# A change to a kernel

A Trainium2 kernel in raw Bass. Each change is traced through the code before it is run; then its result is given, and at the end why.

## The inputs

The reference program's inputs, by name, type and shape:

~~~text
x: float32 [8, 112, 256]
ctx_1024: float32 [8, 375, 256]
g_xattn: float32 [2]
g_ffn: float32 [2]
L0_xattn_Wq: float32 [256, 256]
L0_xattn_Wkv: float32 [256, 512]
L0_xattn_Wp: float32 [256, 256]
L0_xattn_bp: float32 [256]
L0_xattn_ln_g: float32 [16]
L0_xattn_ln_b: float32 [16]
L0_ffn_weight: float32 [256, 256]
L0_ffn_aux_weight1: float32 [256, 256]
L0_ffn_aux_weight2: float32 [256, 256]
L0_ffn_bias: float32 [256]
L1_xattn_Wq1: float32 [256, 512]
L1_xattn_Wk1: float32 [256, 512]
L1_xattn_Wv1: float32 [256, 512]
L1_xattn_Wk2: float32 [256, 512]
L1_xattn_Wv2: float32 [256, 512]
L1_xattn_Wo: float32 [512, 256]
L1_xattn_bo: float32 [256]
L1_ffn_gate_w: float32 [8, 256]
L1_ffn_gate_up_proj: float32 [8, 2048, 256]
L1_ffn_down_proj: float32 [8, 256, 1024]
~~~

## The kernel

This version passes the check below. Parts that the changes do not touch are left out, as marked.

~~~python
import itertools
import numpy as np
import concourse.bass as bass
from concourse import mybir
from contextlib import ExitStack
F = mybir.dt.float32
FR = mybir.dt.float32r
I32 = mybir.dt.int32
U32 = mybir.dt.uint32
BF = mybir.dt.bfloat16
ALU = mybir.AluOpType
ACT = mybir.ActivationFunctionType
AX = mybir.AxisListType
NB, NQ, NC, D = 8, 112, 375, 256
H0, H1 = 16, 8
NT = NB * NQ
NE, NI = 8, 1024
# ... lines 18 to 20 left out
ROW = D + 2
# ... lines 22 to 37 left out
    def wait_ge(self, sem, value):
        if self.met[-1].get(sem.name, 0) < value:
            self.eng.wait_ge(sem, value)
            self.met[-1][sem.name] = value
# ... lines 42 to 48 left out
NPAIR = NB * H1 // 2
# ... lines 50 to 57 left out
    if stage in ("wo", "f2"):
        return "res", i[0] % NB, 2 if stage == "f2" else 1 if i[0] < NB else 3
    if stage in ("kp", "v"):
# ... lines 61 to 84 left out
TAIL0 = ((27.84, 'ob'), (31.17, 'obT'), (31.05, 'aw'), (33.66, 'awT'), (33.1, 'aT'), (45.62, 'wo'),
        (48.03, 'res', 1), (58.73, 'stats', 1), (66.45, 'norm', 1), (71.61, 'xt', 1), (72.05, 'xtc', 1),
        (75.81, 'f2'), (76.42, 'res', 2), (77.78, 'rtanh'), (79.41, 'radd'), (79.57, 'stats', 2), (82.4, 'norm', 2),
        (84.41, 'xt', 2), (84.42, 'xtc', 2))
FFW = ((0.19, 'ff0'), (-2.27, 'ff0c'), (9.88, 'ff1'), (12.11, 'ff1c'), (20.84, 'ff2'), (24.55, 'ff2c'))
PAIRS2 = ((0.39, 'S', 0), (1.04, 'S', 1), (1.21, 'sc', 0), (3.15, 'sc', 1), (6.6, 'T', 0), (9.43, 'T', 1),
        (13.86, 'V', 0), (14.09, 'V', 1))
PAIR_LAST = ((-5.35, 'S', 0), (-3.05, 'S', 1), (3.54, 'S', 2), (3.51, 'T', 0), (10.15, 'S', 3), (8.04, 'T', 1),
        (11.69, 'V', 0), (10.39, 'T', 2), (14.23, 'V', 1), (16.4, 'T', 3), (20.16, 'V', 2), (21.4, 'V', 3))
# ... lines 94 to 105 left out
TAIL1 = ((9.3, 'aT'), (13.03, 'wo'), (13.96, 'res', 3), (14.45, 'stats', 3), (16.56, 'norm', 3), (21.37, 'xt', 3),
        (19.79, 'xtc', 3), (22.95, 'rt0'), (21.87, 'rt1'), (21.87, 'rt2'), (23.72, 'rt3'), (26.3, 'rt4'),
        (29.8, 'rt5'))
TAIL_NEXT = ((5.07, 'aT'), (10.7, 'wo'), (10.29, 'res', 3), (19.58, 'stats', 3), (21.51, 'norm', 3),
        (27.33, 'xt', 3), (23.26, 'xtc', 3), (28.97, 'rt0'), (27.38, 'rt1'), (28.73, 'rt2'), (29.81, 'rt3'),
        (45.06, 'rt4'), (54.9, 'rt5'))
TAIL_LAST = ((0.6, 'rv'), (3.94, 'rb'), (3.44, 'rbc'), (6.05, 'aT'), (12.14, 'wo'), (11.96, 'res', 3),
        (12.99, 'stats', 3), (15.67, 'norm', 3), (32.66, 'xtc', 3), (36.67, 'rt1'), (39.15, 'rt2'), (61.25, 'rt3'),
# ... lines 114 to 123 stand in the diff
        (60.48, 'split', 4), (151.52, 'split', 5))
WEIGHTS = ((2.33, 'wkv', 0), (26.73, 'wkv', 1), (148.95, 'w2', 0), (149.57, 'w2', 1), (164.61, 'w1', 0),
        (202.89, 'w1', 1), (129.19, 'wx', 0), (156.11, 'wx', 1))
ROOTED = ((1, 0),)
RC, RP = 6, 4
WARM = {("kp", 0, 1, 0): 36, ("spk", 0, 2): 24, ("rt4", NB - 1): 14, ("xin", 0): 62,
        ("up", 0, 0): 10}
WARM_BANK = {("up", 0, 0): 5}
def attention_order():
    order, timed = Order(), []
    TQ, TP, TL = 5.5, 6.4, 4.4
    T1 = TQ * NQUAD + 4
    def at(time, *entry):
        timed.append((time, len(timed), entry))
    for d, stage, *i in FIRST:
        at(d, stage, *i)
    for b in range(3, NB):
        at(14.0 + 0.1 * b, "stats0", b)
    for b in range(NB):
        t = 4 * TQ * b
        for d, stage, *i in (PREP if b >= 2 else ()) + (VALUES if b >= 2 else VALUES_1 if b else ()) + TAIL0:
            at(t + d, stage, b, *i)
    for d, stage in FFW:
        at(d, stage)
    for q in range(NQUAD):
        for d, stage in QUAD:
            at(TQ * q + d, stage, q)
    pair_at = [T1 + TP * p if p < NPAIR - 4 else T1 + TP * (NPAIR - 4) + TL * (p - NPAIR + 4) for p in range(NPAIR)]
    for b in range(NB):
        for d, stage, *i in PREP1 if b else FIRST1:
            at(pair_at[4 * max(b - 1, 0)] + d, stage, b, *i)
        for d, stage, *i in ODD if b % 2 else EVEN if b else EVEN_FIRST:
            at(pair_at[4 * max(b - 1, 0)] + d, stage, b if b % 2 else b // 2, *i)
    for p, (n, f) in enumerate(PAIRED):
        last = n == 2 * NB - 1
        for d, stage, odd in () if last else PAIRS2:
            if odd == p % 2:
                at(pair_at[p - odd] + d, stage, n, f)
        if f == H1 // 2 - 1:
            for d, stage, *i in TAIL_LAST if last else TAIL_NEXT if n == 2 * NB - 2 else TAIL1:
                at(pair_at[p] + d, stage, n if stage in ("rv", "rb", "rbc", "aT", "wo") else n - NB, *i)
    for d, stage, f in PAIR_LAST:
        at(pair_at[NPAIR - 4] + d, stage, 2 * NB - 1, f)
    at(T1 + 5, "rconst")
    at(pair_at[NPAIR - 4], "tok")
    for d, stage, k in WEIGHTS:
# ... lines 170 to 181 stand in the diff
    for entry in listed[:cut] + list(ENDING):
        order.put(*entry)
    return order
def expert_order():
    order = Order()
    put = order.put
    for x in range(2):
# ... lines 189 to 202 left out
    for i in range(len(units) + 2):
        if i < len(units):
            x, dc = units[i]
            put("up", x, dc)
            if dc == 0 and x:
                put("split", x, 5)
# ... lines 209 to 234 left out
def build(nc, A, out):
    ctx = ExitStack()
    with ctx:
# ... lines 238 to 240 left out
        def s(name):
            if name not in sems:
                sems[name] = ctx.enter_context(nc.semaphore("s_" + name))
            return sems[name]
# ... lines 245 to 252 left out
        ps = ctx.enter_context(nc.psum_tensor("ps", [128, 8, 512], F))
        ident = sb("ident", [128, 128])
        X = sb("X", [NQ, NB, D])
        XN = sb("XN", [NQ, NB, ROW])
# ... lines 257 to 262 left out
        tg = sb("tg", [128, 4])
# ... lines 264 to 292 left out
        WOG = tile("WO", 128, 4, D + NE)
        WO, WG = WOG[:, :, 0:D], WOG[:, :, D:D + NE]
# ... lines 295 to 298 left out
        XT = XTf[:, :].rearrange("p (a b) -> p a b", a=2)
# ... lines 300 to 304 left out
        GC = sb("GC", [128, 2, NE])
        bo = sb("bo", [128, 2])
        left = sb("left", [NQ, 2, NE])
        dev = sb("dev", [NQ, 1])
        logit = sb("logit", [NQ, NE])
        bias = sb("bias", [NQ, 3, D])
        PF = sb("P", [128, 5120])
        WoT = PF[:, 0:1024].rearrange("p (k n) -> p k n", k=2)
        P = PF[0:NQ, 0:2048].rearrange("p (a b) -> p a b", a=4)
        PT = PF[:, 2048:4736].rearrange("p (a b) -> p a b", a=6)
# ... lines 315 to 329 left out
        rT, ob, aw, aT = S2[:, 512:960], S2[:, 512:960], S2[0:NQ, 1024:1536], S2[:, 1536:1984]
        FT, FC = (S2[:, o:o + 512].rearrange("p (a b) -> p a b", a=2) for o in (2048, 2560))
        tt = sb("tt", [NQ, 2, D])
# ... lines 333 to 384 left out
        o_ = order.n
# ... lines 386 to 393 left out
        def bank(*entry):
            return 5 + bank_use[entry][0]
        def bank_sem(*entry):
            return s(f"bank{bank_use[entry][0]}")
        def emptied(*entries):
            values = {}
            for entry in entries:
                k, n = bank_use[entry]
                values[k] = max(values.get(k, 0), n)
            return [(s(f"bank{k}"), v) for k, v in values.items()]
# ... lines 404 to 444 left out
        def tensor_attention(e, w):
            def take(*entry):
                k, n = bank_use[entry]
                if n > 1:
                    w.wait_ge(s(f"bank{k}"), n - 1)
                return 5 + k
            for stage, *i in order.entries:
# ... lines 452 to 472 left out
                        for sem_, v in emptied(("xt", b, 0)):
# ... lines 474 to 624 left out
                elif stage == "S":
# ... lines 626 to 636 left out
                    for sem_, v in emptied(*products):
# ... lines 638 to 664 left out
                elif stage == "V":
# ... lines 666 to 669 left out
                    if f == 0:
# ... lines 671 to 674 left out
                        for sem_, v in emptied(*(("v1", b, j) for j in range(4))):
# ... lines 676 to 684 left out
                elif stage == "rb":
# ... lines 686 to 692 left out
                    t.then_inc(s("rb"), 1)
                elif stage == "obT":
                    b, = i
                    bk = take(stage, b)
# ... lines 697 to 700 left out
                elif stage == "awT":
                    n, = i
                    bk = take(stage, n)
                    for sem_, v in emptied(("obT", n)):
# ... lines 705 to 709 left out
                elif stage == "wo":
                    n, = i
                    bk = take(stage, n)
                    nt, W = (2, Wp) if n < NB else (4, WO)
                    w.wait_ge(s("in_Wp" if n < NB else "in_WO"), 16)
                    if n < NB:
                        for sem_, v in emptied(("awT", n)):
                            w.wait_ge(sem_, v)
                    else:
                        w.wait_ge(s("aT1"), n - NB + 1)
                    if NB <= n < LAST_A:
                        w.wait_ge(s("ws"), 6)
                    for g in range(nt):
                        if NB <= n < LAST_A:
# ... lines 724 to 730 stand in the diff
                        else:
                            t = e.matmul(ps[0:NQ, bk, 0:256], aT[:, g * NQ:(g + 1) * NQ], W[:, g, :],
                                         start=(g == 0), stop=(g == nt - 1))
                    t.then_inc(s("wo"), 1)
                elif stage == "rg":
                    bk = take(stage)
                    w.wait_ge(s("in_GW"), 16)
                    w.wait_ge(s("pool0"), MH_SET)
                    for k in range(2):
                        t = e.matmul(ps[:, bk, 0:NE], mhalf[:, 0:1].to_broadcast([128, 128]), GW[:, k, :],
# ... lines 741 to 766 stand in the diff
                    bk = take(stage, b)
                    for sem_, v in emptied(("ff2",), ("xt", b, 1)):
                        w.wait_ge(sem_, v)
                    for k in range(2):
                        t = e.matmul(ps[0:NQ, bk, 0:256], XT[:, k, b * NQ:(b + 1) * NQ], FW[0][:, k, :],
                                     start=(k == 0), stop=(k == 1))
                    t.then_inc(s("f2"), 1)
                elif stage == "rt0":
                    b, = i
                    bk = take(stage, b)
                    w.wait_ge(s("in_GW"), 16)
                    for sem_, v in emptied(("xt", b, 3)):
                        w.wait_ge(sem_, v)
                    for k in range(2):
                        t = e.matmul(ps[0:NQ, bk, 0:8], XT[:, k, b * NQ:(b + 1) * NQ], GW[:, k, :],
                                     start=(k == 0), stop=(k == 1))
                    t.then_inc(s("rt0"), 1)
                elif stage == "rt4":
                    b, = i
                    bk = take(stage, b)
# ... lines 787 to 790 left out
                    t.then_inc(s("rt4"), 1)
        def tensor_experts(e, w):
            w.wait_ge(s("prob"), 2 * NPAIR)
            w.wait_ge(s("pt_act"), NPAIR)
            w.wait_ge(s("pt_dve"), NPAIR)
            w.wait_ge(s("aT1"), NB)
            for sem_, v in emptied(*bank_use):
                w.wait_ge(sem_, v)
            count = {}
            for stage, *i in moe.entries:
# ... lines 801 to 834 left out
                elif stage == "down":
# ... lines 836 to 841 left out
                    for dc, t_ in parts:
# ... lines 843 to 849 left out
                        for c2 in range(2):
                            o, wo = c2 * 256 + t_ * 128, 4096 + (2 * dc + c2) * 256
# ... lines 852 to 1014 left out
        def vector_attention(e, w):
            for stage, *i in order.entries:
# ... lines 1017 to 1040 left out
                elif stage == "wx":
                    n, high, low = cross_weights(*i)
# ... lines 1043 to 1048 left out
                elif stage in ("wkv", "w2", "w1"):
                    W, high, low, n = weights_split(stage, *i)
# ... lines 1051 to 1078 left out
                elif stage == "ksc":
# ... lines 1080 to 1093 left out
                    e.tensor_tensor(out_, kraw[:, p, :].rearrange("p (h d) -> p h d", d=16),
                                    sr[:, p, :].unsqueeze(2).to_broadcast([125, 32, 16]), ALU.mult).then_inc(s("ksc"), 1)
# ... lines 1096 to 1105 left out
                elif stage == "k1c":
# ... lines 1107 to 1111 left out
                    w.wait_ge(s("k1a"), o_("k1", b, f))
                    e.tensor_tensor(KK[buf][:, 2 * f + 1, NQ:487], ps[:, bk, 0:NC], f_(KK[buf][:, 2 * f, NQ:487]),
                                    ALU.subtract).then_inc(bank_sem("k1", b, f), 1)
                elif stage == "k1xc":
                    g, h = i
                    fs = slice(2 * h, 2 * h + 2)
                    w.wait_ge(s("k1xa"), o_("k1xc", g, h))
                    e.tensor_tensor(token_keys(0, 1)[:, fs, :], product_of("k1x", g, h, 0), f_(token_keys(0, 0)[:, fs, :]),
                                    ALU.subtract).then_inc(bank_sem("k1x", g, h), 1)
                elif stage == "q1c":
                    g, h = i
                    fs = slice(2 * h, 2 * h + 2)
                    w.wait_ge(s("q1a"), o_("q1c", g, h))
                    e.scalar_tensor_tensor(QL[0][:, 1, fs, :], product_of("q1", g, h, 0), 0.125, f_(QL[0][:, 0, fs, :]),
                                           ALU.mult, ALU.subtract).then_inc(bank_sem("q1", g, h), 1)
# ... lines 1127 to 1147 left out
                elif stage == "rv":
                    w.wait_ge(s("prob"), 2 * NPAIR)
                    e.reciprocal(rd[:, 0:8], rsum_last[:, :]).then_inc(s("rd"), 1)
                    w.wait_ge(s("rd"), NB + 1)
                    w.wait_ge(s("wo"), LAST_A)
                    e.tensor_copy(rinv_last, rd[:, 0:8].unsqueeze(2).to_broadcast([NQ, 8, 64])).then_inc(
                        s("rinv_last"), 1)
                elif stage == "aT" and NB <= i[0] < LAST_A:
                    n, = i
                    w.wait_ge(s("wo"), n)
                    w.wait_ge(s("aT1a"), n - NB + 1)
                    e.tensor_tensor(aTs[1], ps[:, 4, 0:4 * NQ], f_(aTs[0]), ALU.subtract).then_inc(s("aT1"), 1)
                elif stage == "aT" and i[0] == LAST_A:
                    n, = i
                    w.wait_ge(s("wo"), n)
                    w.wait_ge(s("av"), scores_of(n))
                    for sem_, v in emptied(("rb", n)):
                        w.wait_ge(sem_, v)
                    e.tensor_tensor(aT[:, :], ps[:, 4, 0:4 * NQ], rT, ALU.mult).then_inc(s("aT1"), 1)
                elif stage == "T":
# ... lines 1168 to 1174 left out
                elif stage == "aw":
# ... lines 1176 to 1179 left out
                    pv = ps[0:NQ, bank("obT", b), :].rearrange("p (h d) -> p h d", d=32)
                    e.reciprocal(rd[:, :].unsqueeze(2), pv[:, :, 16:17]).then_inc(s("rd"), 1)
                    w.wait_ge(s("rd"), b + 1)
                    e.tensor_tensor(aw[:, 0:256].rearrange("p (h d) -> p h d", d=16), pv[:, :, 0:16],
                                    rd[:, :].unsqueeze(2).to_broadcast([NQ, 16, 16]),
                                    ALU.mult).then_inc(bank_sem("obT", b), 1)
                elif stage == "res":
                    b, r = i
                    src = ("f2", b) if r == 2 else ("wo", b if r == 1 else NB + b)
# ... lines 1189 to 1202 stand in the diff
                        e.scalar_tensor_tensor(X[:, b, :], tt[:, b % 2, :], tg[0:NQ, gi:gi + 1], X[:, b, :],
                                               ALU.mult, ALU.add).then_inc(s("radd"), 1)
                elif stage == "rgc":
                    w.wait_ge(s("rfold"), 1)
# ... lines 1207 to 1224 stand in the diff
                    b, = i
                    w.wait_ge(s("rtanh"), b + 1)
                    e.scalar_tensor_tensor(X[:, b, :], tt[:, b % 2, :], tg[0:NQ, 2:3], X[:, b, :],
                                           ALU.mult, ALU.add).then_inc(s("radd"), 1)
                elif stage == "low":
                    split_low(e, w, *i)
                elif stage in ("rt1", "rt2", "rt3", "rt5"):
# ... lines 1232 to 1234 left out
        def product_of(stage, g, h, z):
            return ps[:, bank(stage, g, h), 0:448].rearrange("p (f z n) -> p f z n", f=2, z=2)[:, :, z, :]
# ... lines 1237 to 1239 left out
        def query_shift(e, w, b):
            qn = heads(KN[b % 2][0:NQ, 3, :])
            w.wait_ge(s("ksc"), o_("ksc", b, 0))
# ... lines 1243 to 1245 left out
            e.tensor_tensor(qn[:, :, 0:16], qn[:, :, 0:16], Bt.rearrange("p (h d) -> p h d", d=16),
                            ALU.add).then_inc(s("qaff"), 1)
# ... lines 1248 to 1254 left out
        def inverse_roots(e, w, k, part):
# ... lines 1256 to 1258 left out
            w.wait_ge(s("kss"), o_("kss", *ROOTED[k - 1]) if k else 2)
            w.wait_ge(s("dve0"), Q_SET)
            if k:
                w.wait_ge(s("ksc"), o_("ksc", 0, part.start))
                w.wait_ge(s("roots"), 11 * k)
            e.tensor_scalar(v, both, 1.0 / 16, EPS, ALU.mult, ALU.add).then_inc(s("roots"), 1)
            w.wait_ge(s("roots"), 11 * k + 1)
            e.tensor_scalar(y.bitcast(I32), v.bitcast(I32), -0.5, 1597463007.0, ALU.mult, ALU.add).then_inc(s("roots"), 1)
            e.tensor_scalar(half, v, -0.5, None, ALU.mult)
            n = 11 * k + 2
            for _ in range(3):
                w.wait_ge(s("roots"), n)
                e.tensor_tensor(t, y, y, ALU.mult).then_inc(s("roots"), 1)
                w.wait_ge(s("roots"), n + 1)
                e.tensor_tensor(t, t, half, ALU.mult).then_inc(s("roots"), 1)
                w.wait_ge(s("roots"), n + 2)
                e.scalar_tensor_tensor(y, t, 1.5, y, ALU.add, ALU.mult).then_inc(s("roots"), 1)
# ... lines 1276 to 1289 left out
        def keys_copy(e, w, b, j):
            w.wait_ge(s("spk"), o_("spk", b, j))
# ... lines 1292 to 1295 left out
            src = ps[:, bank("spk", b, j), 0:500].rearrange("p (g n) -> p g n", g=4)
            if j == 2:
                t = e.activation(dst, src, ACT.Copy)
            else:
                t = e.tensor_copy(dst, src)
            t.then_inc(bank_sem("spk", b, j), 1)
        def pt_copy(e, w, n, f, z):
# ... lines 1303 to 1309 left out
            dst, src = PT[0:125, 2 * (p % 3) + z, 0:wd], ps[0:125, turned_bank(n, f) + z, 0:wd]
            if z == 0:
                e.activation(dst, src, ACT.Copy).then_inc(s("pt_act"), 1)
            else:
                e.tensor_copy(dst, src).then_inc(s("pt_dve"), 1)
        def vector_route(e, w, stage, b):
            c = RC * b
            if stage == "rt1" and b == NB - 1:
                for sem_, v in emptied(("wo", LAST_A)):
# ... lines 1319 to 1321 left out
                e.max_index(ix[:, b, :], m8[:, b, :], logit[:, :]).then_inc(s("left"), 1)
                e.tensor_tensor(gates[:, b, 3:4], m8[:, b, 1:2], m8[:, b, 0:1], ALU.subtract).then_inc(s("left"), 1)
            elif stage == "rt1":
                bk = bank("rt0", b)
                w.wait_ge(s("rt0"), b + 1)
                e.max(m8[:, b, :], ps[0:NQ, bk, 0:8]).then_inc(s("rmax"), 1)
                w.wait_ge(s("rmax"), b + 1)
# ... lines 1329 to 1335 stand in the diff
                w.wait_ge(s("rconst"), 4)
                e.tensor_tensor(hot[:, b, :, :], ix[:, b, 0:2].unsqueeze(2).to_broadcast([NQ, 2, NE]), number[:, :, :],
                                ALU.is_equal).then_inc(s("rchain"), 1)
                w.wait_ge(s("rchain"), c + 1)
                e.tensor_tensor(chosen[:, b, :], hot[:, b, 0, :], hot[:, b, 1, :], ALU.add).then_inc(s("rchain"), 1)
            elif stage == "rt3":
                ex, one, inv = (gates[:, b, k:k + 1] for k in range(3))
                w.wait_ge(s("rexp"), b + 1)
                e.tensor_scalar(one, ex, 1.0, None, ALU.add).then_inc(s("rchain"), 1)
# ... lines 1345 to 1347 left out
                e.tensor_scalar(XN[:, b, D:D + 1], inv, tg[0:NQ, 3:4], None, ALU.mult).then_inc(s("rchain"), 1)
                e.scalar_tensor_tensor(XN2[b][:, D:D + 1], ex, inv, tg[0:NQ, 3:4], ALU.mult,
                                       ALU.mult).then_inc(s("rchain"), 1)
            else:
                k, j, bk = b % 2, 1 - b % 2, bank("rt4", b)
                w.wait_ge(s("rt4"), b + 1)
                if b == 0:
                    w.wait_ge(s("rconst"), 5)
                else:
                    for sem_, v in emptied(("rt4", b - 1)):
                        w.wait_ge(sem_, v)
                w.wait_ge(s("rchain"), c + 1)
                e.tensor_tensor(place_[:, b, :], ps[0:NQ, bk, 0:8], base_[:, k, :], ALU.add).then_inc(s("rplace"), 1)
                e.tensor_tensor(base_[:, j, :], ps[0:NQ, bk, 8:16], base_[:, k, :],
                                ALU.add).then_inc(bank_sem("rt4", b), 1)
                w.wait_ge(s("rplace"), RP * b + 1)
                e.tensor_tensor(at_hot[:, b, :, :], hot[:, b, :, :],
                                place_[:, b, :].unsqueeze(1).to_broadcast([NQ, 2, NE]), ALU.mult).then_inc(s("rplace"), 1)
                w.wait_ge(s("rplace"), RP * b + 2)
                e.tensor_reduce(pos_f[:, b, :], at_hot[:, b, :, :], AX.X, ALU.add).then_inc(s("rplace"), 1)
                w.wait_ge(s("rplace"), RP * b + 3)
                e.tensor_copy(pos[:, b, :], pos_f[:, b, :]).then_inc(s("rplace"), 1)
        def vector_experts(e, w):
            w.wait_ge(s("rt4"), NB)
            for sem_, v in emptied(("rt4", NB - 1)):
# ... lines 1373 to 1376 left out
            e.tensor_reduce(gates[:, 0, 3:4], place_[:, 0, :], AX.X, ALU.max).then_inc(s("cnt0"), 1)
            w.wait_ge(s("cnt0"), 3)
            e.tensor_copy(cnt[:, NE:NE + 1], gates[:, 0, 3:4]).then_inc(s("cnt"), 1)
            e.tensor_reduce(fold[:, :], ident[:, :].rearrange("p (g t) -> p t g", g=4), AX.X, ALU.add).then_inc(s("cnt0"), 1)
# ... lines 1381 to 1384 left out
            for stage, *i in moe.entries:
# ... lines 1386 to 1396 left out
                elif stage == "up":
# ... lines 1398 to 1401 left out
                    e.tensor_tensor(H32[:, n % 2, :], SG[:, n % 2, :], ps[:, PAIRS[u % 3][1], :],
                                    ALU.mult).then_inc(s(f"pair{u % 3}"), 1)
# ... lines 1404 to 1409 left out
                elif stage == "down" and i[1] == 3:
# ... lines 1411 to 1415 left out
                    e.tensor_scalar(YS[:, k, :], ps[:, 5, 0:256], weight(x, 0), None, ALU.mult).then_inc(s("yc0"), 1)
                    if x == NE - 1:
                        w.wait_ge(s("down"), 8 * NE)
                        w.wait_ge(s(f"y{k + 1}"), 16 * (x // 2))
                        e.tensor_scalar(YS[:, k + 1, :], ps[:, 6, 0:256], weight(x, 1), None,
                                        ALU.mult).then_inc(s("yc1"), 1)
                elif stage == "over":
                    x, = i
                    with e.If(count[x] > 256):
# ... lines 1425 to 1427 left out
                        e.tensor_tensor(H_, G_, small_banks(x)[1], ALU.mult).then_inc(s("over_dve"), 1)
# ... lines 1429 to 1455 left out
        def vector_tile(e, w, k):
# ... lines 1457 to 1459 left out
            for q in range(2):
                w.wait_ge(pe, 8 * k + 3 + 2 * q)
                w.wait_ge(act, 6 * k + 2 + q)
                e.tensor_tensor(HS[:, q * 512:(q + 1) * 512], SG[:, q, :], ps[:, 2 * q + 1, :], ALU.mult).then_inc(dve, 1)
# ... lines 1464 to 1474 left out
        def scalar_start(e, w):
            e.dma_start(CT[:, :, 0:375], A["ctxT"].rearrange("(k p) n -> p k n", p=128)[:, :, 0:375]).then_inc(s("in_ct0"), 16)
            e.dma_start(Wq0[:, :, :], A["L0_xattn_Wq"].rearrange("(k p) n -> p k n", p=128)).then_inc(s("in_Wq"), 16)
            e.dma_start(G, A["lng16"].partition_broadcast(NQ)).then_inc(s("in_gb"), 16)
            e.dma_start(Bt, A["lnb16"].partition_broadcast(NQ)).then_inc(s("in_gb"), 16)
            e.dma_start(gt[:, 0:2], A["g_xattn"].partition_broadcast(128)).then_inc(s("in_gates"), 16)
            e.dma_start(gt[:, 2:4], A["g_ffn"].partition_broadcast(128)).then_inc(s("in_gates"), 16)
            w.wait_ge(s("pool0"), MH_SET)
            e.activation(tg[:, 0:1], mhalf[:, 0:1], ACT.Tanh).then_inc(s("act0"), 1)
            w.wait_ge(s("act0"), 1)
            w.wait_ge(s("in_gates"), 32)
            e.activation(tg[:, :], gt[:, :], ACT.Tanh).then_inc(s("act0"), 1)
        def scalar_attention(e, w):
            for stage, *i in order.entries:
                if stage == "xtc":
                    b, r = i
                    if (b, r) == (NB - 1, 3):
                        w.wait_ge(s("norm"), o_("norm", b, r))
                    else:
                        w.wait_ge(s("xt"), o_("xt", b, r))
                        e.activation(XT[:, :, b * NQ:(b + 1) * NQ],
                                     ps[:, bank("xt", b, r), 0:2 * NQ].rearrange("p (k n) -> p k n", k=2),
                                     ACT.Copy).then_inc(bank_sem("xt", b, r), 1)
# ... lines 1498 to 1504 stand in the diff
                    buf = CS[b % 2]
                    w.wait_ge(s("in_ct2"), 16)
                    w.wait_ge(s("pool0"), PAD_SET)
                    if stage == "cs" and b >= SPLIT_FROM + 2 or stage == "cs1" and b < 2:
                        last = b - 2 if stage == "cs" else NB - 2 + b
                        for p in range(2):
                            w.wait_ge(s("kp"), o_("kq", last, p))
                            w.wait_ge(s("v"), o_("vc", last, p))
                    elif stage == "cs1":
                        for f in range(4):
                            w.wait_ge(s("k1"), o_("k1", b - 2, f))
                            w.wait_ge(s("v1"), o_("v1", b - 2, f))
                    e.activation(buf[:, 0, :, 0:NC], CT[:, :, b * NC:(b + 1) * NC], ACT.Copy).then_inc(s("csa"), 1)
                elif stage == "xs1":
                    g, = i
                    for sem_, v in emptied(("xt", 2 * g, 2), ("xt", 2 * g + 1, 2)):
                        w.wait_ge(sem_, v)
                    if g:
                        w.wait_ge(s("v1"), o_("v1", 2 * g - 1, 0))
                        w.wait_ge(s("k1x"), o_("k1x", g - 1, 1))
                        w.wait_ge(s("q1"), o_("q1", g - 1, 1))
                    else:
                        context_products_done(w)
                    e.activation(XS[0], XT[:, :, 2 * g * NQ:(2 * g + 2) * NQ], ACT.Copy).then_inc(s("xsa"), 1)
# ... lines 1529 to 1532 left out
                elif stage == "w1" and i[0]:
                    w.wait_ge(s("in_WO"), 16)
                    w.wait_ge(s("wo"), NB)
# ... lines 1536 to 1539 left out
                elif stage in ("wkv", "w2", "w1"):
                    k, = i
                    W, high, _, _ = weights_split(stage, k)
                    if stage == "wkv":
                        w.wait_ge(s("dve0"), KV_SET)
                        for b, p in itertools.product(range(SPLIT_FROM), range(2)):
                            w.wait_ge(s("v" if k else "kp"), o_("vc" if k else "kq", b, p))
# ... lines 1547 to 1553 left out
                elif stage == "kq":
                    b, p = i
                    w.wait_ge(s("kp"), o_("kq", b, p))
                    if b:
                        w.wait_ge(s("kss"), o_("kss", b - 1, p))
                        w.wait_ge(s("ksc"), o_("ksc", b - 1, p))
                    e.activation(sq[:, p, :], ps[0:125, bank("kp", b, p, 0), :], ACT.Square).then_inc(s("sq"), 1)
                    e.activation(kraw[:, p, :], ps[0:125, bank("kp", b, p, 0), :], ACT.Copy).then_inc(bank_sem("kp", b, p, 0), 1)
                elif stage == "vc":
                    b, p = i
                    w.wait_ge(s("v"), o_("vc", b, p))
# ... lines 1565 to 1568 left out
                    e.activation(V0[b % 2].rearrange("p j (h d) -> p (j h) d", d=32)[:, lo:lo + n, 0:16],
                                 ps[0:125, bank("v", b, p, 0), 0:16 * n].rearrange("p (h d) -> p h d", d=16),
                                 ACT.Copy).then_inc(bank_sem("v", b, p, 0), 1)
                elif stage == "spkc" and i[1] == 2:
                    keys_copy(e, w, *i)
                elif stage == "spqc":
# ... lines 1575 to 1578 left out
                    e.activation(QA[b % 2], ps[:, bank("spq", b), 0:448], ACT.Copy).then_inc(bank_sem("spq", b), 1)
                elif stage == "qt2c":
# ... lines 1581 to 1585 left out
                    e.activation(QB[b % 2][:, k * NQ:(k + 1) * NQ], ps[:, bank("qt2", q), 0:NQ],
                                 ACT.Copy).then_inc(bank_sem("qt2", q), 1)
# ... lines 1588 to 1594 left out
                elif stage in ("ff0c", "ff1c", "ff2c"):
                    src = stage[:3]
                    dst = {"ff0": FT, "ff1": FC, "ff2": FW[0]}[src]
                    w.wait_ge(s("ff"), int(src[2]) + 1)
                    w.wait_ge(s("dve0"), Q_SET)
                    e.activation(dst, ps[:, bank(src), :].rearrange("p (a b) -> p a b", a=2),
                                 ACT.Copy).then_inc(bank_sem(src), 1)
                elif stage == "k1c":
                    b, f = i
                    n, buf, bk = NB + b, b % 2, bank("k1", b, f)
                    w.wait_ge(s("k1"), o_("k1", b, f))
# ... lines 1606 to 1610 left out
                elif stage in ("k1xc", "q1c"):
# ... lines 1612 to 1614 left out
                    w.wait_ge(s(of), o_(of, g, h))
# ... lines 1616 to 1635 left out
                elif stage == "v1c":
                    b, j = i
                    n, rows = NB + b, NQ if j == 0 else 125
                    w.wait_ge(s("v1"), o_("v1", b, j))
                    if b >= 2:
                        w.wait_ge(s("av"), scores_of(n - 2))
                    else:
                        first_layer_left(w, b)
                    e.activation(VV[b % 2][0:rows, j, :], ps[0:rows, bank("v1", b, j), :],
                                 ACT.Copy).then_inc(bank_sem("v1", b, j), 1)
                elif stage == "S":
                    p = pair(*i)
                    if p >= 2:
# ... lines 1649 to 1655 stand in the diff
                        w.wait_ge(s("nm"), 2 * p + z + 1)
                        h = 2 * i[1] + z
                        e.activation(P[:, k, 0:487], ps[0:NQ, scores_bank(*i) + z, 0:487], ACT.Exp, bias=nm[:, k:k + 1],
                                     accum_out=rsum[:, k:k + 1] if i[0] < LAST_A else rsum_last[:, h:h + 1]).then_inc(
                                         s("prob"), 1)
                elif stage == "T":
                    pt_copy(e, w, *i, 0)
                elif stage == "rbc":
                    n, = i
                    w.wait_ge(s("rb"), 1)
                    w.wait_ge(s("wo"), n)
                    e.activation(rT, ps[:, bank("rb", n), 0:4 * NQ], ACT.Copy).then_inc(bank_sem("rb", n), 1)
                elif stage == "aT" and i[0] < LAST_A:
                    n, = i
                    if n >= 1:
                        w.wait_ge(s("wo"), n)
                    if n < NB:
                        w.wait_ge(s("awT"), n + 1)
                        e.activation(aT[:, 0:2 * NQ], ps[:, bank("awT", n), 0:2 * NQ], ACT.Copy).then_inc(
                            bank_sem("awT", n), 1)
# ... lines 1676 to 1678 left out
                elif stage == "rtanh":
                    b, = i
                    for sem_, v in emptied(("f2", b)):
                        w.wait_ge(sem_, v)
                    e.activation(tt[:, b % 2, :], tt[:, b % 2, :], ACT.Tanh).then_inc(s("rtanh"), 1)
                elif stage == "split":
                    if i[1] == 0:
                        w.wait_ge(s("v1"), order.total["v1"])
                    if i[1] >= 4:
                        w.wait_ge(s("scores"), 2 * scores_of(2 * NB - 2))
                    split_high(e, w, *i)
# ... lines 1690 to 1696 stand in the diff
                        continue
                    w.wait_ge(s("rmax"), b + 1)
                    e.activation(gates[:, b, 0:1], m8[:, b, 0:1], ACT.Exp, bias=m8[:, b, 1:2],
                                 scale=-1.0).then_inc(s("rexp"), 1)
        def context_products_done(w):
            w.wait_ge(s("kp"), order.total["kq"])
            w.wait_ge(s("v"), order.total["vc"])
        def scalar_experts(e, w):
            w.wait_ge(s("rstd"), 2 * order.total["stats"])
            w.wait_ge(s("norm"), order.total["norm"])
            e.activation(ve[:, 0:1], mhalf[0:NQ, 0:1], ACT.Silu)
            w.wait_ge(s("scatter"), 32 * NB)
            e.dma_start(XG[:, 1, :], xs[128:256, 0:D]).then_inc(s("xg_first"), 16)
            count = {}
            for stage, *i in moe.entries:
                if stage == "split":
# ... lines 1713 to 1820 left out
        def pool_attention(e, w):
            for stage, *i in order.entries:
                if stage == "rs0":
                    bs = slice((0, 1, 3)[i[0]], (1, 3, NB)[i[0]])
                    w.wait_ge(s("stats0"), 2 * bs.stop)
                    e.tensor_scalar(ve[:, bs], mv[:, bs, 1], EPS, None, ALU.add).then_inc(s("rstd0"), 1)
                    w.wait_ge(s("rstd0"), 2 * i[0] + 1)
                    e.tensor_tensor(rstd[:, bs], ve[:, bs], mhalf[0:NQ, bs], ALU.pow).then_inc(s("rstd0"), 1)
                elif stage == "stats":
                    b, r = i
                    k = 2 * o_("stats", b, r)
                    w.wait_ge(s("stats"), k)
                    e.tensor_scalar(ve[:, b:b + 1], mv[:, b, 1:2], EPS, None, ALU.add).then_inc(s("rstd"), 1)
# ... lines 1834 to 1836 left out
                elif stage == "kss" and i[0] and tuple(i) not in ROOTED:
                    b, p = i
                    k = scaled(b, p)[1]
                    w.wait_ge(s("kss"), o_("kss", b, p))
                    w.wait_ge(s("sr"), k - 2)
                    e.tensor_scalar(sv[:, p, :], ss[:, p, :], 1.0 / 16, EPS, ALU.mult, ALU.add).then_inc(s("sr"), 1)
                    w.wait_ge(s("sr"), k - 1)
                    if b:
                        w.wait_ge(s("ksc"), o_("ksc", b - 1, p))
                    e.tensor_tensor(sr[:, p, :], sv[:, p, :], mhalf[0:125, 0:32], ALU.pow).then_inc(s("sr"), 1)
                elif stage == "qg":
                    b, = i
                    for sem_, v in emptied(("kp", b, 0, 0)):
# ... lines 1850 to 1852 left out
                    e.tensor_tensor(q, q, G, ALU.mult).then_inc(s("qg"), 1)
                elif stage == "fill":
# ... lines 1855 to 1864 left out
                    e.memset(ZT.rearrange("p (a b) -> p a b", b=ROW)[:, :, D + 1:ROW],
# ... lines 1866 to 1868 left out
                elif stage == "rconst":
# ... lines 1870 to 1874 left out
                    e.tensor_copy(number[:, :, :], ebi[:, 1, :].unsqueeze(1).to_broadcast([NQ, 2, NE])).then_inc(
# ... lines 1876 to 1885 left out
                    e.tensor_copy(tri[:, :], below).then_inc(s("rconst"), 1)
                    w.wait_ge(s("kp"), order.total["kq"])
                    w.wait_ge(s("v"), order.total["vc"])
                    e.iota(token_i[:, :], pattern=[[NQ, NB]], base=0, channel_multiplier=1).then_inc(s("rconst"), 1)
                    w.wait_ge(s("rconst"), 9)
                    e.tensor_copy(XN[:, :, D + 1:ROW], token_i[:, :].unsqueeze(2)).then_inc(s("rconst"), 1)
                    b = 0
# ... lines 1893 to 1898 stand in the diff
                    w.wait_ge(s("q1"), order.total["q1"])
                    e.tensor_copy(XN2s[2][0][:, :, D + 1:ROW], token_i[:, 6:8].unsqueeze(2)).then_inc(s("tok"), 1)
                elif stage == "sc":
                    p = pair(*i)
                    w.wait_ge(s("rinv"), p + 1)
                    for z in range(2):
                        k = 2 * (p % 2) + z
                        e.tensor_scalar(P[:, k, 0:487], P[:, k, 0:487], rinv[:, k:k + 1], 1.0, ALU.mult,
                                        ALU.mult).then_inc(s("psc"), 1)
                elif stage == "rt5":
                    b, = i
                    w.wait_ge(s("norm"), o_("norm", b, 3))
# ... lines 1911 to 1914 left out
                    for z, rows in enumerate((XN[:, b, :], XN2[b])):
# ... lines 1916 to 1977 left out
        def sync_start(e, w):
            def pk(name):
                return A[name].rearrange("(k p) n -> p k n", p=128)
            e.dma_start(Wkv[:, :, 0:256], pk("L0_xattn_Wkv")[:, :, 0:256]).then_inc(s("in_Wk"), 16)
            e.dma_start(X[:, 0, :], A["x"][0]).then_inc(s("in_x0"), 16)
            e.dma_start(Wkv[:, :, 256:512], pk("L0_xattn_Wkv")[:, :, 256:512]).then_inc(s("in_Wv"), 16)
            for what in ("in_Wk", "in_ct0", "in_Wq"):
                w.wait_ge(s(what), 16)
            e.dma_start(CT[:, :, 375:750], pk("ctxT")[:, :, 375:750]).then_inc(s("in_ct1"), 16)
            e.dma_start(X[:, 1:3, :], A["x"][1:3].rearrange("b p d -> p b d")).then_inc(s("in_x1"), 16)
            for k, n in enumerate(("L0_ffn_weight", "L0_ffn_aux_weight1", "L0_ffn_aux_weight2")):
                e.dma_start(FW[k][:, :, :], pk(n)).then_inc(s("in_FW"), 16)
            e.dma_start(CT[:, :, 750:3000], pk("ctxT")[:, :, 750:3000]).then_inc(s("in_ct2"), 16)
            e.dma_start(X[:, 3:NB, :], A["x"][3:NB].rearrange("b p d -> p b d")).then_inc(s("in_x"), 16)
            e.dma_start(Wp[:, :, :], pk("L0_xattn_Wp")).then_inc(s("in_Wp"), 16)
            for k, n in enumerate(("L0_xattn_bp", "L0_ffn_bias", "L1_xattn_bo")):
                e.dma_start(bias[:, k, :], A[n].partition_broadcast(NQ)).then_inc(s("in_b"), 16)
            for n in w1n:
# ... lines 1996 to 2006 stand in the diff
            for b in range(NB - 2):
                store_base(e, w, b)
        def store_base(e, w, b):
            w.wait_ge(s("radd"), radd_value(b, 3))
            e.dma_start(out[b], X[:, b, :]).then_inc(s("base"), 16)
        def sync_experts(e, w):
            for stage, *i in moe.entries:
                if stage == "load":
# ... lines 2015 to 2019 left out
                    if x == 2:
                        w.wait_ge(s("scores"), 2 * scores_of(2 * NB - 1))
                        w.wait_ge(s("wo"), order.total["wo"])
# ... lines 2023 to 2026 left out
                    src = A["dwnT"][x] if c == 2 else A["gupT"][x, :, c * 2048:(c + 1) * 2048]
                    e.dma_start(WR[x % 3][:, c * 2048:(c + 1) * 2048], src).then_inc(s(f"wg{x % 3}{c}"), 16)
# ... lines 2029 to 2043 left out
                elif stage == "ahead":
# ... lines 2045 to 2050 left out
                    e.dma_start(XG[0:SMALL, 4, :], xs[row:row + SMALL, 0:D]).then_inc(s("xg4"), 16)
                elif stage == "over" and i[0] == 0:
                    count = counts(e, w)
                elif stage == "far":
                    with e.If(count[NE] > FAR_FROM):
                        w.met.append(dict(w.met[-1]))
                        for x in range(NE):
                            with e.If(count[x] > FAR_FROM):
# ... lines 2059 to 2063 left out
                                for c in range(3):
                                    src = A["dwnT"][x] if c == 2 else A["gupT"][x, :, c * 2048:(c + 1) * 2048]
                                    e.dma_start(WR[0][:, c * 2048:(c + 1) * 2048], src).then_inc(s("far_w"), 16)
                                for k, (first, n_rows) in enumerate(FAR_TILES):
                                    row = x * NT + first
                                    sent_before(w, x, k)
                                    e.dma_start(XG[0:n_rows, 4, :], xs[row:row + n_rows, 0:D]).then_inc(s("far_x"), 16)
                                    e.dma_start(EX[0:n_rows, x, 2, :], xs[row:row + n_rows, D:ROW]).then_inc(s("far_x"), 16)
# ... lines 2072 to 2141 left out
~~~

## The check

Each version is built for the chip and then run in the instruction-level simulator with its race detector on. The run must end, and the outputs must be finite and agree with the reference within bounds. A version can fail by a data race, a semaphore race, a deadlock, NaN or inf, wrong values, a read of memory that it has not written, or a refusal by the build. The simulator fills memory that was never written with NaN and refuses most reads of bytes that still belong to an earlier tile.

## Change 1, to the kernel above

~~~diff
--- before.py
+++ after.py
@@ -114,10 +114,10 @@
         (65.88, 'rt4'), (67.25, 'rt5'))
 ENDING = (("v1", 7, 3), ("T", 15, 0), ("S", 15, 2), ("wo", 14), ("res", 6, 3), ("v1c", 7, 3), ("T", 15, 1),
           ("S", 15, 3), ("stats", 6, 3), ("T", 15, 2), ("V", 15, 0), ("split", 0, 0), ("rv", 15), ("V", 15, 1),
-          ("norm", 6, 3), ("T", 15, 3), ("low", 0, 0), ("rb", 15), ("rbc", 15), ("V", 15, 2), ("xt", 6, 3),
-          ("xtc", 6, 3), ("V", 15, 3), ("aT", 15), ("rt0", 6), ("rt1", 6), ("rt2", 6), ("rt3", 6), ("split", 0, 1),
-          ("split", 0, 2), ("split", 0, 3), ("split", 0, 4), ("wo", 15), ("rt4", 6), ("res", 7, 3), ("stats", 7, 3),
-          ("rt5", 6), ("rt1", 7), ("rt2", 7), ("rt4", 7), ("norm", 7, 3), ("xtc", 7, 3), ("rt5", 7), ("rt3", 7),
+          ("norm", 6, 3), ("T", 15, 3), ("low", 0, 0), ("xt", 6, 3), ("xtc", 6, 3), ("rb", 15), ("rbc", 15),
+          ("V", 15, 2), ("rt0", 6), ("rt1", 6), ("rt2", 6), ("V", 15, 3), ("aT", 15), ("rt4", 6), ("rt5", 6),
+          ("rt3", 6), ("split", 0, 1), ("split", 0, 2), ("split", 0, 3), ("split", 0, 4), ("wo", 15), ("res", 7, 3),
+          ("stats", 7, 3), ("rt1", 7), ("rt2", 7), ("rt4", 7), ("rt5", 7), ("norm", 7, 3), ("xtc", 7, 3), ("rt3", 7),
           ("split", 0, 5))
 LATE_LOW = 1
 SPLIT = ((11.85, 'split', 0), (16.62, 'low', 0), (23.92, 'split', 1), (43.72, 'split', 2), (45.12, 'split', 3),
@@ -170,12 +170,14 @@
         at(d, stage, k)
     for d, stage, c in SPLIT:
         at(pair_at[NPAIR - 4] + d, stage, 0, c)
-    at(90.0, "rg")
-    at(92.0, "rgc")
-    at(110.0, "rw")
-    at(112.0, "rwc")
-    at(pair_at[12] + 1.0, "rp")
-    at(pair_at[12] + 2.0, "rpc")
+    at(TQ * 24 + 7.75, "rg")
+    at(TQ * 24 + 7.76, "rgc")
+    for h in range(2):
+        at(TQ * (26 + h) + (4.4 if h == 0 else 2.25), "rw", h)
+        at(TQ * (26 + h) + (4.41 if h == 0 else 2.26), "rwc", h)
+    at(pair_at[14], "bias")
+    at(pair_at[NPAIR - 4] - 5.36, "rp")
+    at(pair_at[NPAIR - 4] - 5.34, "rpc")
     listed = [entry for _, _, entry in sorted(timed)]
     cut = listed.index(ENDING[0])
     assert set(listed[cut:]) == set(ENDING) and len(listed) - cut == len(ENDING)
@@ -724,7 +726,7 @@
                             t = matmul3(e, ps[0:NQ, bk, 0:256], [a[:, g * NQ:(g + 1) * NQ] for a in aTs],
                                         [W_[:, g % 2, :] for W_ in WOs[g // 2]], g == 0, g == nt - 1)
                         elif n == LAST_A:
-                            for sem_, v in emptied(("rw",)):
+                            for sem_, v in emptied(("rw", 0), ("rw", 1)):
                                 w.wait_ge(sem_, v)
                             t = e.matmul(ps[0:NQ, bk, 0:D + NE], aT[:, g * NQ:(g + 1) * NQ], WOG[:, g, :],
                                          start=(g == 0), stop=(g == nt - 1))
@@ -741,26 +743,28 @@
                                      start=(k == 0), stop=(k == 1))
                     t.then_inc(s("rfold"), 1)
                 elif stage == "rw":
-                    bk = take(stage)
+                    h, = i
+                    bk = take(stage, h)
                     w.wait_ge(s("in_wob"), 32)
                     for sem_, v in emptied(("rg",)):
                         w.wait_ge(sem_, v)
-                    for g in range(4):
+                    for g in range(2):
+                        o = (2 * h + g) * 128
                         for k in range(2):
-                            t = e.matmul(ps[:, bk, g * NE:(g + 1) * NE], WoT[:, k, g * 128:(g + 1) * 128], GC[:, k, :],
+                            t = e.matmul(ps[:, bk, g * NE:(g + 1) * NE], WoT[:, k, o:o + 128], GC[:, k, :],
+                                         start=(k == 0), stop=(k == 1))
+                    if h == 0:
+                        for k in range(2):
+                            t = e.matmul(ps[0:NQ, bk, 2 * NE:3 * NE], bo[:, k:k + 1].to_broadcast([128, NQ]), GC[:, k, :],
                                          start=(k == 0), stop=(k == 1))
                     t.then_inc(s("rfold"), 1)
                 elif stage == "rp":
                     bk = take(stage)
-                    w.wait_ge(s("in_wob"), 32)
                     for sem_, v in emptied(("xt", NB - 1, 2), ("rg",)):
                         w.wait_ge(sem_, v)
                     for k in range(2):
-                        e.matmul(ps[0:NQ, bk, 0:NE], XT[:, k, (NB - 1) * NQ:NB * NQ], GC[:, k, :], start=(k == 0),
-                                 stop=(k == 1))
-                    for k in range(2):
-                        t = e.matmul(ps[0:NQ, bk, NE:2 * NE], bo[:, k:k + 1].to_broadcast([128, NQ]), GC[:, k, :],
-                                     start=(k == 0), stop=(k == 1))
+                        t = e.matmul(ps[0:NQ, bk, 0:NE], XT[:, k, (NB - 1) * NQ:NB * NQ], GC[:, k, :], start=(k == 0),
+                                     stop=(k == 1))
                     t.then_inc(s("rfold"), 1)
                 elif stage == "f2":
                     b, = i
@@ -1189,14 +1193,20 @@
                     bi, gi = ((0, 0), (1, 2), (2, 1))[r - 1]
                     w.wait_ge(s("in_b"), 48)
                     w.wait_ge(s(src[0]), o_(*src))
-                    t = e.tensor_tensor(tt[:, b % 2, :], ps[0:NQ, bank(*src), 0:256], bias[:, bi, :], ALU.add)
+                    if (b, r) == (NB - 1, 3):
+                        w.wait_ge(s("tok"), 3)
+                        w.wait_ge(s("act0"), 2)
+                        e.scalar_tensor_tensor(X[:, b, :], ps[0:NQ, bank(*src), 0:256], tg[0:NQ, gi:gi + 1], X[:, b, :],
+                                               ALU.mult, ALU.add).then_inc(s("radd"), 1)
+                    else:
+                        t = e.tensor_tensor(tt[:, b % 2, :], ps[0:NQ, bank(*src), 0:256], bias[:, bi, :], ALU.add)
                     if (b, r) == (NB - 1, 3):
                         for sem_, v in emptied(("rp",)):
                             w.wait_ge(sem_, v)
                         t = e.scalar_tensor_tensor(logit[:, :], ps[0:NQ, bank(*src), D:D + NE], tg[0:NQ, 1:2],
                                                    left[:, 0, :], ALU.mult, ALU.add)
                     t.then_inc(bank_sem(*src), 1)
-                    if r != 2:
+                    if r != 2 and (b, r) != (NB - 1, 3):
                         w.wait_ge(s("act0"), 2)
                         for sem_, v in emptied(src):
                             w.wait_ge(sem_, v)
@@ -1207,18 +1217,23 @@
                     e.scalar_tensor_tensor(GC[:, :, :], ps[:, bank("rg"), 0:NE].unsqueeze(1).to_broadcast([128, 2, NE]),
                                            1.0 / 128, GW[:, :, :], ALU.mult, ALU.add).then_inc(bank_sem("rg"), 1)
                 elif stage == "rwc":
-                    w.wait_ge(s("rfold"), 2)
+                    h, = i
+                    w.wait_ge(s("rfold"), 2 + h)
                     w.wait_ge(s("in_WO"), 16)
-                    e.tensor_copy(WG, ps[:, bank("rw"), 0:4 * NE].rearrange("p (g n) -> p g n", g=4)).then_inc(
-                        bank_sem("rw"), 1)
+                    t = e.tensor_copy(WG[:, 2 * h:2 * h + 2, :],
+                                      ps[:, bank("rw", h), 0:2 * NE].rearrange("p (g n) -> p g n", g=2))
+                    if h == 0:
+                        w.wait_ge(s("act0"), 2)
+                        t = e.tensor_scalar(left[:, 1, :], ps[0:NQ, bank("rw", h), 2 * NE:3 * NE], tg[0:NQ, 1:2], None,
+                                            ALU.mult)
+                    t.then_inc(bank_sem("rw", h), 1)
                 elif stage == "rpc":
-                    w.wait_ge(s("rfold"), 3)
-                    w.wait_ge(s("act0"), 2)
+                    w.wait_ge(s("rfold"), 4)
+                    for sem_, v in emptied(("rw", 0)):
+                        w.wait_ge(sem_, v)
                     w.wait_ge(s("rstd"), 2 * o_("stats", NB - 1, 2))
-                    e.tensor_scalar(left[:, 1, :], ps[0:NQ, bank("rp"), NE:2 * NE], tg[0:NQ, 1:2], None,
-                                    ALU.mult).then_inc(s("left"), 1)
                     e.tensor_tensor(dev[:, :], ve[:, NB - 1:NB], rstd[:, NB - 1:NB], ALU.mult).then_inc(s("left"), 1)
-                    w.wait_ge(s("left"), 2)
+                    w.wait_ge(s("left"), 1)
                     e.scalar_tensor_tensor(left[:, 0, :], ps[0:NQ, bank("rp"), 0:NE], dev[:, :], left[:, 1, :], ALU.mult,
                                            ALU.add).then_inc(bank_sem("rp"), 1)
                 elif stage == "radd":
@@ -1329,7 +1344,7 @@
                 e.max_index(ix[:, b, :], m8[:, b, :], ps[0:NQ, bk, 0:8]).then_inc(bank_sem("rt0", b), 1)
             elif stage == "rt2":
                 if b == NB - 1:
-                    w.wait_ge(s("left"), 4)
+                    w.wait_ge(s("left"), 3)
                 else:
                     for sem_, v in emptied(("rt0", b)):
                         w.wait_ge(sem_, v)
@@ -1498,7 +1513,7 @@
                     if r == 3:
                         w.wait_ge(s("rconst"), 12)
                         if b >= 6:
-                            w.wait_ge(s("tok"), 1)
+                            w.wait_ge(s("tok"), 3)
                         e.activation(XN2[b][:, 0:D], XN[:, b, 0:D], ACT.Copy).then_inc(s("xn2"), 1)
                 elif stage in ("cs", "cs1"):
                     b, = i
@@ -1649,7 +1664,7 @@
                         w.wait_ge(s("tr"), 2 * p - 2)
                     elif p == 1:
                         w.wait_ge(s("av0"), NQUAD)
-                    for sem_, v in emptied(("rw",)):
+                    for sem_, v in emptied(("rw", 0), ("rw", 1)):
                         w.wait_ge(sem_, v)
                     for z in range(2):
                         k = 2 * (p % 2) + z
@@ -1690,7 +1705,7 @@
                 elif stage == "rt1":
                     b, = i
                     if b == NB - 1:
-                        w.wait_ge(s("left"), 4)
+                        w.wait_ge(s("left"), 3)
                         w.wait_ge(s("rstd"), 2 * o_("stats", b, 3))
                         e.activation(gates[:, b, 0:1], gates[:, b, 3:4], ACT.Exp,
                                      scale=rstd[:, b:b + 1]).then_inc(s("rexp"), 1)
@@ -1893,6 +1908,16 @@
                     for to, n in XN2s[0:2]:
                         e.tensor_copy(to[:, :, D + 1:ROW], token_i[:, b:b + n].unsqueeze(2)).then_inc(s("rconst"), 1)
                         b += n
+                elif stage == "bias":
+                    w.wait_ge(s("act0"), 2)
+                    w.wait_ge(s("in_b"), 48)
+                    w.wait_ge(s("norm"), o_("norm", NB - 1, 2))
+                    for sem_, v in emptied(("xt", NB - 1, 2)):
+                        w.wait_ge(sem_, v)
+                    e.tensor_scalar(XN[:, NB - 1, 0:D], bias[:, 2, :], tg[0:NQ, 1:2], 1.0, ALU.mult,
+                                    ALU.mult).then_inc(s("tok"), 1)
+                    w.wait_ge(s("tok"), 1)
+                    e.tensor_tensor(X[:, NB - 1, :], X[:, NB - 1, :], XN[:, NB - 1, 0:D], ALU.add).then_inc(s("tok"), 1)
                 elif stage == "tok":
                     w.wait_ge(s("v1"), order.total["v1"])
                     w.wait_ge(s("k1x"), order.total["k1x"])
@@ -1996,11 +2021,11 @@
                 e.dma_start(W1[n], pk("L1_xattn_" + n)).then_inc(s("in_" + n), 16)
             e.dma_start(WO, pk("L1_xattn_Wo")).then_inc(s("in_WO"), 16)
             e.dma_start(GW[:, :, :], pk("gate_wT")).then_inc(s("in_GW"), 16)
-            e.dma_start(WoT, pk("WoT")).then_inc(s("in_wob"), 16)
-            e.dma_start(bo[:, :], A["boT"]).then_inc(s("in_wob"), 16)
         def sync_attention(e, w):
             w.wait_ge(s("pool0"), ZT_SET)
             w.wait_ge(s("sc0"), 8)
+            e.dma_start(WoT, A["WoT"].rearrange("(k p) n -> p k n", p=128)).then_inc(s("in_wob"), 16)
+            e.dma_start(bo[:, :], A["boT"]).then_inc(s("in_wob"), 16)
             dz = xs.rearrange("(p r) d -> p (r d)", p=128)
             for k in range(14):
                 e.dma_start(dz[:, k * 4 * ROW:(k + 1) * 4 * ROW], ZT).then_inc(s("zero"), 16)
~~~

### Trace

1. Hunks in order.
 - ENDING is reordered: xt/xtc(6,3) before rb, rt0/rt1/rt2(6) before V(15,3), rt4/rt5(6) before rt3(6), rt5(7) before norm(7,3).
 - rg, rw, rp are retimed; rw and rwc get an index h; a stage "bias" is added.
 - wo(15) waits for both rw banks.
 - PE rw makes two groups per h, plus the bo product at h=0; rp loses the bo product and the in_wob wait.
 - res(7,3) writes X directly from PSUM.
 - rwc(h) writes WG halves and, at h=0, left[:,1]; rpc waits rfold 4 and left 1.
 - rt2 and ACT rt1 wait left 3, xtc waits tok 3, and ACT S waits both rw.
 - Pool gets "bias".
 - The WoT and bo DMAs move into sync_attention.

2. ENDING as a set. The assertion is `set(listed[cut:]) == set(ENDING)`. The old and new replaced parts hold the same members: xt, xtc, rb, rbc, V 2 and 3, aT, rt0 to rt5 of 6, split 1 to 4, wo 15, res/stats/norm/xtc 7, rt1 to rt5 of 7 without rt0. The retimed entries must lie before ("v1",7,3). NPAIR is 32. With H0=16 and four heads per quad, NQUAD is 32 (its own line is left out), so T1=180 and pair_at[28]=359.2. rp is at 353.84 and bias at pair_at[14]=269.6. tok already sat at 359.2. The assertion stays satisfied if the first ENDING entry is later than rp, as it was later than tok.

3. Does the new order make a cycle? PE runs xt(6,3), rb, V(15,2), rt0(6), V(15,3), rt4(6), wo(15). xt(6,3) needs norm(6,3), listed earlier. ACT runs xtc(6,3) before rbc, and xtc needs tok 3. Pool tok needs v1 total, the first ENDING entry, so it can be reached. DVE runs rt1(6) and rt2(6), which need rt0(6), then aT(15), which needs V and rbc. PE rt4(6) presumably needs rt2(6) (its waits are left out), already queued ahead of aT on DVE. DVE rt5(6) needs rt4(6), which does not depend on wo(15). No cycle among these.

4. Pool rt5(6) stands before DVE rt3(6), and its hidden lines may wait for rt3's rchain. DVE rt3(6) waits rexp 7 from ACT rt1(6), also earlier. Pool then reaches stats(7,3), and DVE res(7,3) follows rt3(6). This closes without a loop.

5. Pool rt5(7) has `w.wait_ge(s("norm"), o_("norm", b, 3))` and now precedes norm(7,3). If Pool itself made norm, it would wait for ever. The printed Pool branches show no norm; the gap after its stats branch is three lines, room for the wait and the pow only. ACT waits norm in xtc(7,3), just where it copies XN. The norm writer is left out; DVE, which has gaps big enough, is the natural place. DVE rt5(7) waits only for rt4, rchain, emptied(rt4,6) and its own rplace increments, so norm and rt3(7) follow it freely. ACT rt1(7) needs left 3 and rstd from Pool stats(7,3), ahead of rt5(7). Not closed by a printed norm line, but nothing printed makes the loop.

6. rfold counts: rg 1, rw0 2, rw1 3, rp 4. Waits are 1, `2 + h`, 4. All increments are PE matmuls in order, so each threshold has one meaning.

7. PSUM in rw(0): columns 0:8, 8:16 and 16:24 of one bank, each a start/stop pair finished before the next start. The Trainium skill's PSUM page says first_mm clears bits and not data, so completed groups survive. rw(1) does two groups at o=256 and 384. WG[:, 2:4] matches those chunks. rwc(0) signals only on its last instruction; that page calls the VectorE queue strict FIFO, and both instructions are DVE. An issue queue alone is not a proof of completion, but the "PSUM bank × reader" release also follows the per-op pipeline drain stated for VectorE, where a next op does not start until the pipe empties.

8. left counts. rpc now increments once (dev). max_index and the subtract give 2 and 3. The three hidden lines before max_index have room for the emptied wait body, max and its wait; the old total of 4 agrees with max counting elsewhere. 4-1=3 in both waits. left[:,1] is written in rwc(0); rpc waits `emptied(("rw", 0))`, then left 1 for dev. Both operands are covered.

9. tok counts. bias gives 1 and 2, and the tok stage gives 3. Both are Pool, 269.6 before 359.2. Both external waits became 3. A wait of 1 inside bias can be met only by the first increment.

10. Bias memory. XN[:,7,0:256] serves as scratch: its reader xt(7,2), near 238, is closed by the emptied wait, its writer by the norm wait. X[:,7] was read by norm(7,2), also waited. The next X access is res(7,3), behind tok 3; norm(7,3) comes after that through stats, so the scratch is free. Two Pool instructions with a dependency have the tok 1 wait between them, as the GPSIMD page asks. Operands are all SBUF, so legal for Pool. in_b 48 and act0 2 cover bias and tg.

11. res(7,3) arithmetic. X + tg·bo comes from Pool, then + tg·ps on DVE. The gate index is 1 and the bias index 2, as in the table. `t` is unset in the first branch but set by the logit instruction before `t.then_inc`. radd still gets one increment. The removed emptied(src) wait protected tt, which is unused here. One PSUM input each: legal. The store of base 7 is left out but can still use the same radd value.

12. Routing term. left[:,0] = XT(7,2)·GC·dev + left[:,1]. XT came from X before bias was added, so the bias counts once. ve[:,7] and rstd[:,7] change only at stats(7,3), after res, which waits rp emptied. XT column block 7 is not rewritten by xtc(7,3), which skips its copy. Any hidden alias of it before 353.84 cannot be seen.

13. WoT lies in PF[:,0:1024], shared with P. The DMA is now issued after sc0 8. rw(0) is at 147.4 and rw(1) at 150.75, with in_wob 32 waited by rw(0) on PE; rw(1) repeats it. ACT S first writes P near 180.4 and waits both rw emptied, so P cannot overwrite unread weights. Could the later DMA hit an earlier user of those bytes? Before, WoT held them from the start until rw, so first-layer work did not use them. ZT_SET and sc0 8 need early work only, ahead of quad 26, so rw does not hang. The SP rearrange equals pk. rp no longer uses bo, so its lost in_wob wait is harmless.

14. Bank bookkeeping for ("rw", h) depends on hidden Order code. The name rwc with the same index fits the visible pattern of xt/xtc and ff0/ff0c. rg, rw and rp each have a drain shortly after them.

15. Weighing: no fault follows from printed lines. The riskiest access is Pool's in-place rewrite of X[:,7] with XN scratch, closed by the norm and emptied(xt) waits and by `w.wait_ge(s("tok"), 3)` before res(7,3). Remaining risk is the hidden norm engine and bank code, where a deadlock would show. The forecast is a pass.

Verdict before the run: it passes the check (chance of passing: 82 in 100).

### Result

The version passed the check. It also gave the right result on a Trainium2 chip.

## Why change 1 passed

A near version deadlocked:

~~~text
DeadlockException: Deadlock detected!
simulate(): machine quiescent with 33 timeline(s) still parked — deadlock:
  core 0 I-2166: parked on SemWait { wait: SyncWait { sync_type: semaphore, id: 214, ant_name: Some("s_tr"), wait_mode: sem_ge_imm, wait_value: Some(17), wait_reg: None }, receive_overhead_ns: 8 }
  core 0 I-4388: parked on SemWait { wait: SyncWait { sync_type: semaphore, id: 167, ant_name: Some("s_rstd"), wait_mode: sem_ge_imm, wait_value: Some(34), wait_reg: None }, receive_overhead_ns: 7 }
[cut]
~~~

From that version to this one:

~~~diff
--- before.py
+++ after.py
@@ -176,5 +176,5 @@
         at(TQ * (26 + h) + (4.4 if h == 0 else 2.25), "rw", h)
         at(TQ * (26 + h) + (4.41 if h == 0 else 2.26), "rwc", h)
-    at(pair_at[8], "bias")
+    at(pair_at[14], "bias")
     at(pair_at[NPAIR - 4] - 5.36, "rp")
     at(pair_at[NPAIR - 4] - 5.34, "rpc")
~~~

The new Pool stage "bias" could most easily have broken as a self-wait on an in-order queue. It waits `w.wait_ge(s("norm"), o_("norm", NB - 1, 2))` and the emptied xt(7,2). Norm's own lines are left out, but the parked wait on `s_rstd` agrees that it needs the rstd that Pool itself makes in its "stats" branch. Pool follows the sorted list, so stats(7,2) must be listed before bias.

For b=7, t is 154: stats(7,2) is listed at 233.57, norm at 236.4, xt at 238.41 and xtc at 238.42. `at(pair_at[14], "bias")` is 180 + 89.6 = 269.6, after all four.

The near version used `pair_at[8]`, 231.2, which is 2.37 before stats(7,2). Pool then waits for a norm whose rstd lies behind it in its own queue. The parked wait on `s_rstd` for 34 fits: stats(7,2) is likely the 17th stats entry (eight r=1, eight r=2, one r=3), and 2·17 = 34. The wait on `s_tr` for 17 is likely a consequence. The printed part does not show Pool's own parked wait.

The rule comes from the code, the list times and per-engine loops; the message agrees.

The trace in hindsight. The forecast was right, but no step checked the riskiest point. Step 9 compares bias only with tok ("269.6 before 359.2"), and step 10 cites the norm wait without placing Pool's own stats(7,2), 233.57, ahead of bias.

Step 7 is false in leaning on "does not start until the pipe empties": the VectorE page calls that gap "not a data-visibility fence". Step 10's "as the GPSIMD page asks" is false: that page asks for the wait when a different core wrote the partitions, and here both instructions start at partition 0, so each core reads its own.

Step 9's "Both external waits became 3" is false: only the wait in xtc was raised from 1, and the one in res(7,3) is new.

Steps 3, 4, 5, 8, 12 and 14 rested in part on left-out lines. The pass settles the deadlock doubts about rt5, norm and the bank bookkeeping.

To carry over. When a stage is added to an in-order engine queue built from a timed list, list its waits and check that every step behind them which the same engine performs, even indirectly through another engine, is listed earlier.
